# Reordering of scores against transposes in the first attention block, and a retimed step table for the second block's FFN and attention products

A Trainium2 kernel in raw Bass, reviewed for correctness before it was run.

## The reference

~~~python
import numpy as np
import jax
import jax.numpy as jnp
def _softmax(x, axis=-1):
    return jax.nn.softmax(x, axis=axis)
def _gelu(x):
    return jax.nn.gelu(x, approximate=True)
def _silu(x):
    return jax.nn.silu(x)
def _sigmoid(x):
    return jax.nn.sigmoid(x)
def _layernorm(x, axis=-1, eps=1e-05):
    m = jnp.mean(x, axis=axis, keepdims=True)
    v = jnp.var(x, axis=axis, keepdims=True)
    return (x - m) / jnp.sqrt(v + eps)
def _scatter_add(tgt, idx, src, axis=0):
    return tgt.at[idx].add(src)
def _segment_sum(src, seg, n):
    return jax.ops.segment_sum(src, seg, n)
kernel_name = 'mk_hybrid_d1_jaxref_r4_74d2f4'
def setup_inputs(seed: int=0):
    np.random.seed(seed)
    _w = jnp.asarray
    def _L0_attn_a_setup():
        import jax, jax.numpy as jnp
        import numpy as np
        import math
        INPUT_WIDTH = 256
        KEY_WIDTH = 64
        VALUE_WIDTH = 64
        NUM_HEADS = 16
        key = jax.random.key(seed)
        k_x, k_q, k_k, k_v, k_p = jax.random.split(key, 5)
        n, s = (2, 512)
        scale = 1.0 / math.sqrt(INPUT_WIDTH)
        X = jax.random.normal(k_x, (n, s, INPUT_WIDTH), dtype=jnp.float32)
        Wq = jax.random.uniform(k_q, (INPUT_WIDTH, NUM_HEADS * KEY_WIDTH), jnp.float32, -scale, scale)
        Wk = jax.random.uniform(k_k, (INPUT_WIDTH, NUM_HEADS * KEY_WIDTH), jnp.float32, -scale, scale)
        Wv = jax.random.uniform(k_v, (INPUT_WIDTH, NUM_HEADS * VALUE_WIDTH), jnp.float32, -scale, scale)
        p_scale = 1.0 / math.sqrt(NUM_HEADS * VALUE_WIDTH)
        Wpost = jax.random.uniform(k_p, (NUM_HEADS * VALUE_WIDTH, INPUT_WIDTH), jnp.float32, -p_scale, p_scale)
        return {'X': X, 'Wq': Wq, 'Wk': Wk, 'Wv': Wv, 'Wpost': Wpost}
    _L0_attn_a_in = _L0_attn_a_setup()
    def _L0_attn_b_setup():
        import jax, jax.numpy as jnp
        import numpy as np
        NUM_HEADS = 16
        EMBED_DIM = 256
        HEAD_DIM = EMBED_DIM // NUM_HEADS
        ROPE_BASE = 10000.0
        def _split_heads(x):
            B, T, _ = x.shape
            return x.reshape(B, T, NUM_HEADS, HEAD_DIM).transpose(0, 2, 1, 3)
        def _rope(q, k):
            T = q.shape[-2]
            half = HEAD_DIM // 2
            dtype = q.dtype
            pos = jnp.arange(T, dtype=dtype)[:, None]
            idx = jnp.arange(half, dtype=dtype)[None, :]
            inv_freq = 1.0 / ROPE_BASE ** (idx / jnp.asarray(half, dtype))
            angles = pos * inv_freq
            sin = jnp.sin(angles)[None, None]
            cos = jnp.cos(angles)[None, None]
            def rot(x):
                x1, x2 = jnp.split(x, 2, axis=-1)
                return jnp.concatenate([x1 * cos - x2 * sin, x1 * sin + x2 * cos], axis=-1)
            return (rot(q), rot(k))
        key = jax.random.key(seed)
        ks = jax.random.split(key, 5)
        B, T, D = (2, 512, EMBED_DIM)
        s = 1.0 / np.sqrt(D)
        return {'x': jax.random.normal(ks[0], (B, T, D), jnp.float32), 'wq_w': jax.random.normal(ks[1], (D, D), jnp.float32) * s, 'wq_b': jnp.zeros((D,), jnp.float32), 'wk_w': jax.random.normal(ks[2], (D, D), jnp.float32) * s, 'wk_b': jnp.zeros((D,), jnp.float32), 'wv_w': jax.random.normal(ks[3], (D, D), jnp.float32) * s, 'wv_b': jnp.zeros((D,), jnp.float32), 'wo_w': jax.random.normal(ks[4], (D, D), jnp.float32) * s, 'wo_b': jnp.zeros((D,), jnp.float32)}
    _L0_attn_b_in = _L0_attn_b_setup()
    def _L0_ffn_setup():
        import jax, jax.numpy as jnp
        import numpy as np
        EPS = 1e-05
        def _quantize(W):
            gamma = jnp.mean(jnp.abs(W))
            return jnp.clip(jnp.round(W / (gamma + EPS)), -1.0, 1.0)
        key = jax.random.key(seed)
        k_x, k_w1, k_b1, k_w2, k_b2 = jax.random.split(key, 5)
        n_embd = 256
        d_ff = 4 * n_embd
        B, S = (4, 1024)
        bound1 = 1.0 / np.sqrt(n_embd)
        bound2 = 1.0 / np.sqrt(d_ff)
        x = jax.random.normal(k_x, (B, S, n_embd), dtype=jnp.float32)
        W1 = jax.random.uniform(k_w1, (d_ff, n_embd), jnp.float32, -bound1, bound1)
        b1 = jax.random.uniform(k_b1, (d_ff,), jnp.float32, -bound1, bound1)
        W2 = jax.random.uniform(k_w2, (n_embd, d_ff), jnp.float32, -bound2, bound2)
        b2 = jax.random.uniform(k_b2, (n_embd,), jnp.float32, -bound2, bound2)
        return {'x': x, 'W1': W1, 'b1': b1, 'W2': W2, 'b2': b2}
    _L0_ffn_in = _L0_ffn_setup()
    _d = {'L0_attn_a_X': _L0_attn_a_in['X'], 'L0_attn_a_Wq': _L0_attn_a_in['Wq'], 'L0_attn_a_Wk': _L0_attn_a_in['Wk'], 'L0_attn_a_Wv': _L0_attn_a_in['Wv'], 'L0_attn_a_Wpost': _L0_attn_a_in['Wpost'], 'L0_attn_b_wq_w': _L0_attn_b_in['wq_w'], 'L0_attn_b_wq_b': _L0_attn_b_in['wq_b'], 'L0_attn_b_wk_w': _L0_attn_b_in['wk_w'], 'L0_attn_b_wk_b': _L0_attn_b_in['wk_b'], 'L0_attn_b_wv_w': _L0_attn_b_in['wv_w'], 'L0_attn_b_wv_b': _L0_attn_b_in['wv_b'], 'L0_attn_b_wo_w': _L0_attn_b_in['wo_w'], 'L0_attn_b_wo_b': _L0_attn_b_in['wo_b'], 'L0_ffn_W1': _L0_ffn_in['W1'], 'L0_ffn_b1': _L0_ffn_in['b1'], 'L0_ffn_W2': _L0_ffn_in['W2'], 'L0_ffn_b2': _L0_ffn_in['b2']}
    _x0 = _d['L0_attn_a_X']
    _d['L0_attn_a_X'] = jax.random.normal(jax.random.fold_in(jax.random.key(seed), 1), (16, 512, 256), dtype=_x0.dtype)
    del _x0
    return _d
def reference(L0_attn_a_X, L0_attn_a_Wq, L0_attn_a_Wk, L0_attn_a_Wv, L0_attn_a_Wpost, L0_attn_b_wq_w, L0_attn_b_wq_b, L0_attn_b_wk_w, L0_attn_b_wk_b, L0_attn_b_wv_w, L0_attn_b_wv_b, L0_attn_b_wo_w, L0_attn_b_wo_b, L0_ffn_W1, L0_ffn_b1, L0_ffn_W2, L0_ffn_b2):
    def _L0_attn_a_ref(X, Wq, Wk, Wv, Wpost):
        import jax, jax.numpy as jnp
        import numpy as np
        import math
        INPUT_WIDTH = 256
        KEY_WIDTH = 64
        VALUE_WIDTH = 64
        NUM_HEADS = 16
        n, s, _ = X.shape
        Q = (X @ Wq).reshape(n, s, NUM_HEADS, KEY_WIDTH)
        K = (X @ Wk).reshape(n, s, NUM_HEADS, KEY_WIDTH)
        V = (X @ Wv).reshape(n, s, NUM_HEADS, VALUE_WIDTH)
        inv_sqrt_d = 1.0 / math.sqrt(KEY_WIDTH)
        raw_attn = jnp.einsum('bshe,bthe->bsth', Q, K * inv_sqrt_d)
        attn = jax.nn.softmax(raw_attn, axis=2)
        A = jnp.einsum('bsth,bthe->bshe', attn, V).reshape(n, s, NUM_HEADS * VALUE_WIDTH)
        A = jax.nn.gelu(A, approximate=False)
        P = A @ Wpost
        return X + P
    def _L0_attn_b_ref(x, wq_w, wq_b, wk_w, wk_b, wv_w, wv_b, wo_w, wo_b):
        import jax, jax.numpy as jnp
        import numpy as np
        NUM_HEADS = 16
        EMBED_DIM = 256
        HEAD_DIM = EMBED_DIM // NUM_HEADS
        ROPE_BASE = 10000.0
        def _split_heads(x):
            B, T, _ = x.shape
            return x.reshape(B, T, NUM_HEADS, HEAD_DIM).transpose(0, 2, 1, 3)
        def _rope(q, k):
            T = q.shape[-2]
            half = HEAD_DIM // 2
            dtype = q.dtype
            pos = jnp.arange(T, dtype=dtype)[:, None]
            idx = jnp.arange(half, dtype=dtype)[None, :]
            inv_freq = 1.0 / ROPE_BASE ** (idx / jnp.asarray(half, dtype))
            angles = pos * inv_freq
            sin = jnp.sin(angles)[None, None]
            cos = jnp.cos(angles)[None, None]
            def rot(x):
                x1, x2 = jnp.split(x, 2, axis=-1)
                return jnp.concatenate([x1 * cos - x2 * sin, x1 * sin + x2 * cos], axis=-1)
            return (rot(q), rot(k))
        B, T, D = x.shape
        q = _split_heads(x @ wq_w + wq_b)
        k = _split_heads(x @ wk_w + wk_b)
        v = _split_heads(x @ wv_w + wv_b)
        q, k = _rope(q, k)
        scale = HEAD_DIM ** (-0.5)
        logits = jnp.einsum('bhqd,bhkd->bhqk', q, k) * scale
        attn = jax.nn.softmax(logits, axis=-1)
        y = jnp.einsum('bhqk,bhkd->bhqd', attn, v)
        y = y.transpose(0, 2, 1, 3).reshape(B, T, D)
        return y @ wo_w + wo_b
    def _L0_ffn_ref(x, W1, b1, W2, b2):
        import jax, jax.numpy as jnp
        import numpy as np
        EPS = 1e-05
        def _quantize(W):
            gamma = jnp.mean(jnp.abs(W))
            return jnp.clip(jnp.round(W / (gamma + EPS)), -1.0, 1.0)
        Wq1 = _quantize(W1)
        Wq2 = _quantize(W2)
        h = jax.nn.relu(jnp.einsum('bsd,fd->bsf', x, Wq1) + b1)
        out = jnp.einsum('bsf,df->bsd', h, Wq2) + b2
        return out
    x = L0_attn_a_X
    x = x + _L0_attn_a_ref(_layernorm(x, axis=-1), L0_attn_a_Wq, L0_attn_a_Wk, L0_attn_a_Wv, L0_attn_a_Wpost)
    x = x + _L0_ffn_ref(_layernorm(x, axis=-1), L0_ffn_W1, L0_ffn_b1, L0_ffn_W2, L0_ffn_b2)
    x = x + _L0_attn_b_ref(_layernorm(x, axis=-1), L0_attn_b_wq_w, L0_attn_b_wq_b, L0_attn_b_wk_w, L0_attn_b_wk_b, L0_attn_b_wv_w, L0_attn_b_wv_b, L0_attn_b_wo_w, L0_attn_b_wo_b)
    x = x + _L0_ffn_ref(_layernorm(x, axis=-1), L0_ffn_W1, L0_ffn_b1, L0_ffn_W2, L0_ffn_b2)
    return x
_drawn_inputs = setup_inputs
def setup_inputs(seed=0):
    import zlib
    import numpy as np
    out = dict(_drawn_inputs(seed))
    spreads = {'L0_attn_b_wq_b': (0.0, 0.8),
     'L0_attn_b_wk_b': (0.0, 0.8),
     'L0_attn_b_wv_b': (0.0, 2.0),
     'L0_attn_b_wo_b': (0.0, 2.0)}
    factors = {'L0_attn_a_Wq': 8.0,
     'L0_attn_a_Wk': 8.0,
     'L0_attn_a_Wv': 8.0,
     'L0_attn_a_Wpost': 8.0,
     'L0_attn_b_wq_w': 8.0,
     'L0_attn_b_wk_w': 8.0,
     'L0_attn_b_wv_w': 8.0,
     'L0_attn_b_wo_w': 8.0,
     'L0_ffn_b1': 8.0,
     'L0_ffn_b2': 200.0}
    for name, (base, spread) in spreads.items():
        noise = np.random.default_rng([zlib.crc32(name.encode()), seed]).standard_normal(out[name].shape)
        drawn = base * np.exp(spread * noise) if base else spread * noise
        out[name] = jnp.asarray(drawn.astype(out[name].dtype))
    for name, factor in factors.items():
        out[name] = (out[name] * factor).astype(out[name].dtype)
    return out
~~~

## The kernel before

This version passed the check below.

Parts that the change does not touch are left out, as marked.

~~~python
import concourse.bass as bass
from concourse import mybir
from contextlib import ExitStack
def hybrid_block_kernel(nc, X, WQ, WK, WV, WPOST, WB, BQK, BV, WO, BO, W1T, B1, W2T, B2, COS, SIN, X1, OUT):
    F32, F32R = mybir.dt.float32, mybir.dt.float32r
    ALU = mybir.AluOpType
    ACT = mybir.ActivationFunctionType
    AX = mybir.AxisListType
    P = 128
    BATCH, S, D = X.shape
    TB = S // P
    KT = D // P
    DA = WQ.shape[1]
    H = 16
    HA = DA // H
    HB = D // H
    PAIRS = H // 2
    FF = W1T.shape[1]
    FT = FF // P
    QUADS = H // 4
    EPS = 1e-5
    SCALE_A = float(HA) ** -0.5
    SCALE_B = float(HB) ** -0.5
    UNITS = 2 * H
    HS = S // 2
    KB = 1024
    ctx = ExitStack()
    with ctx:
        arena = ctx.enter_context(nc.sbuf_tensor("arena", [P, 206 * KB // 4], F32))
        ARENA = nc.lookup_mloc(arena).addr
# ... lines 31 to 106 left out
        def ps(name, shape):
            return ctx.enter_context(nc.psum_tensor(name, shape, F32))
# ... lines 109 to 114 left out
        def sem(name):
            h = ctx.enter_context(nc.semaphore(name))
# ... lines 117 to 217 left out
        UNITS_ALL = BATCH * UNITS
        XT, QK_FIRST, VALUE_SLOTS = -9, -7, ((-6, -5, -2, -1), (3, 3, 7, 15))
        POST = ((27, 31), (42, 43))
        STATS, AGGREGATE, POWER, NORMALISE = (-16, -15), -14, -14, (-12, -11)
        RESIDUAL, LOAD_X, SAVE_X, STACK_FIRST = 13, -19, 44, -5
        GELUS = (19, 35)
        HIGHS, LOWS = ((20, 20, 21, 21), (36, 36, 37, 37)), ((20, 21, 22, 23), (36, 37, 38, 39))
        FIRST, LAST = -20, UNITS_ALL + 13
# ... lines 226 to 239 left out
        for slot in range(FIRST, LAST):
            if 0 <= slot < UNITS_ALL:
                fill_of["turn", 0, slot], fill_of["turn", 1, slot] = fills, fills + 1
                fills += 2
# ... lines 244 to 257 left out
        with nc.Block() as block:
# ... lines 259 to 291 left out
            def _(pool):
# ... lines 293 to 306 left out
                for slot in range(FIRST, LAST):
                    if 0 <= slot + 1 < UNITS_ALL:
                        normalise_exps(slot + 1)
                    for n in pairs_at(LOWS, slot):
# ... lines 311 to 318 left out
            def _(pe):
                mm = nc.tensor.matmul
                def scores(u):
                    n, half, h = u // 4, u // 2 % 2, u % 2
                    if u % 4 == 0:
# ... lines 324 to 335 left out
                    for part in range(2):
                        fill = fill_of["turn", part, u]
                        if fill >= 3:
                            wait_emptied(pe, fill - 3)
                        for t in (2 * part, 2 * part + 1):
                            for j in range(2):
                                c = (t % 2) * HS + j * P
                                last = nc.tensor.transpose(bank(fill)[:, c:c + P], e_a[:, u % 3, j, t * P:(t + 1) * P], ident[:, :])
                        last.then_inc(bank_filled[fill % 3], 1)
                def values(n):
                    s, p = n // PAIRS, n % PAIRS
                    for part in range(2):
                        wait_emptied(pe, fill_of["turn", part, 4 * n + 3])
                    if n:
                        pe.wait_ge(copied, n)
                    if p % 4 == 0:
                        for tok in range(TB):
                            wait_emptied(pe, fill_of["v", p // 4, tok, s])
                    for half in range(2):
                        for t in range(TB):
                            for h in range(2):
                                c = (2 * p + h) * HA
                                last = mm(ps_o[HA * h:HA * (h + 1), half * HS:(half + 1) * HS], v_a[:, t, c:c + HA],
                                          et_a[:, (4 * n + 2 * half + h) % 5, t, :], start=(t == 0), stop=(t == TB - 1))
                    last.then_inc(values_done, 1)
                def product(todo):
                    kind, a, b, s = todo
                    fill = fill_of[todo]
                    if fill >= 3:
                        wait_emptied(pe, fill - 3)
                    if kind == "x":
                        pe.wait_ge(xn_ready, TB * (s + 1))
                        for t in range(TB):
                            last = nc.tensor.transpose(bank(fill)[:, t * P:(t + 1) * P], xn_a[:, t, a * P:(a + 1) * P], ident[:, :])
                    elif kind == "qk":
                        if a == 0 and b == 0:
                            for k in range(KT):
                                wait_emptied(pe, fill_of["x", k, 0, s])
                        last = feature_major(bank(fill), xh_a, xl_a, wa_hi, wa_lo, b * DA + a * P)
                    elif kind == "v":
                        last = token_major(bank(fill), xh_a, xl_a, wa_hi, wa_lo, b, 2 * DA + a * S, S)
                    else:
                        pe.wait_ge(parts_ready, PAIRS * s + 4 * a + 4)
                        for t in (2 * b, 2 * b + 1):
                            for k in range(4):
                                p = 4 * a + k
                                parts = parts_of(PAIRS * s + p)
                                for m, (part, w) in enumerate(((0, wpost_hi), (0, wpost_lo), (1, wpost_hi))):
                                    last = mm(bank(fill)[:, (t % 2) * D:(t % 2 + 1) * D], parts[:, part, t * P:(t + 1) * P],
                                              w[:, p, :], start=(k == 0 and m == 0), stop=(k == 3 and m == 2))
                    last.then_inc(bank_filled[fill % 3], 1)
                for slot in range(FIRST, LAST):
                    if 0 <= slot < UNITS_ALL:
                        transposes(slot)
                    if 0 <= slot + 2 < UNITS_ALL:
                        scores(slot + 2)
                    if slot % 4 == 0 and 1 <= slot // 4 <= PAIRS * BATCH:
                        values(slot // 4 - 1)
                    for todo in todo_of.get(slot, []):
                        product(todo)
            @block.scalar
            def _(act):
                def exps(u):
                    act.wait_ge(max_done, u + 1)
                    if u >= 3:
                        wait_filled(act, fill_of["turn", 1, u - 3])
                    for j in range(2):
                        ins = nc.scalar.activation(e_a[:, u % 3, j, :], ps_s[:, 2 * (u % 2) + j, :], ACT.Exp,
                                                   bias=neg_max[:, u % 4, j:j + 1], accum_out=sums[:, u % 4, j:j + 1])
                    ins.then_inc(exp_done, 1)
                def copy_turned(u):
                    fill = fill_of["turn", 1, u]
                    wait_filled(act, fill)
                    if u >= 5:
                        act.wait_ge(values_done, (u - 5) // 4 + 1)
                    emptied(nc.scalar.activation(et_a[:, u % 5, 2:4, :].rearrange("p t s -> p (t s)"), bank(fill), ACT.Copy), fill)
                def high(todo):
                    kind, a, b, s = todo
                    fill = fill_of[todo]
                    if kind == "x":
                        wait_filled(act, fill)
                        nc.scalar.activation(xh_a[:, a, :], bank(fill), ACT.Copy).then_inc(xh_ready, 1)
                    elif kind == "qk":
                        n = PAIRS * s + a
                        wait_filled(act, fill)
                        if b == 0 and n >= 2:
                            act.wait_ge(stacked[n % 2], n // 2 * 6 * 16)
                        nc.scalar.activation(raw_a[:, n % 2, 2 * b, :], bank(fill), ACT.Copy, scale=SCALE_A if b == 0 else 1.0)\
                            .then_inc(hi_ready, 1)
                    elif kind == "v" and value_copy[a][b] == "act":
                        wait_filled(act, fill)
                        if s:
                            act.wait_ge(values_done, PAIRS * (s - 1) + 4 * a + 4)
                        emptied(nc.scalar.activation(v_a[:, b, a * S:(a + 1) * S], bank(fill), ACT.Copy), fill)
                def gelu(n):
                    act.wait_ge(copied, n + 1)
                    nc.scalar.activation(heads_a[:, n % 6, :], heads_a[:, n % 6, :], ACT.Gelu).then_inc(gelu_done, 1)
                for slot in range(FIRST, LAST):
                    for todo in todo_of.get(slot - 1, []):
                        high(todo)
                    if 0 <= slot < UNITS_ALL:
                        copy_turned(slot)
                    if 0 <= slot + 2 < UNITS_ALL:
                        exps(slot + 2)
                    for s in range(BATCH):
                        if slot - UNITS * s in GELUS:
                            first = PAIRS * s + 4 * GELUS.index(slot - UNITS * s)
                            for n in range(first, first + 4):
                                gelu(n)
            @block.vector
            def _(dve):
# ... lines 447 to 463 left out
                def normalise(s, first):
# ... lines 465 to 467 left out
                    for t in (first, first + 1):
                        nc.vector.tensor_scalar(xn_a[:, t, :], x_of(s)[:, t, :], mean_var[:, t, 0:1], rstd[:, t:t + 1],
                                                ALU.subtract, ALU.mult).then_inc(xn_ready, 1)
                def unit_max(u):
                    dve.wait_ge(qk_done, u + 1)
                    nc.vector.reduce_max(neg_max[:, u % 4, :], ps_s[:, 2 * (u % 2):2 * (u % 2) + 2, :], AX.X, negate=True)\
                        .then_inc(max_done, 1)
                def invert(u):
                    dve.wait_ge(exp_done, u + 1)
                    if u >= 4:
                        dve.wait_ge(e_normed, u - 3)
                    nc.vector.reciprocal(recip[:, u % 4, :], sums[:, u % 4, :]).then_inc(recip_ready, 1)
                def copy_turned(u):
                    fill = fill_of["turn", 0, u]
                    wait_filled(dve, fill)
                    if u >= 5:
                        dve.wait_ge(values_done, (u - 5) // 4 + 1)
                    emptied(nc.vector.tensor_copy(et_a[:, u % 5, 0:2, :].rearrange("p t s -> p (t s)"), bank(fill)), fill)
                def low(todo):
                    kind, a, b, s = todo
                    fill = fill_of[todo]
                    if kind == "x":
                        dve.wait_ge(xh_ready, KT * s + a + 1)
                        emptied(nc.vector.tensor_tensor(xl_a[:, a, :], bank(fill), xh_a[:, a, :], ALU.subtract), fill)
                    elif kind == "qk":
                        n = PAIRS * s + a
                        dve.wait_ge(hi_ready, 2 * n + b + 1)
                        ins = nc.vector.scalar_tensor_tensor(raw_a[:, n % 2, 2 * b + 1, :], bank(fill), SCALE_A if b == 0 else 1.0,
                                                             raw_a[:, n % 2, 2 * b, :], ALU.mult, ALU.subtract)
                        emptied(ins, fill)
                    elif kind == "v" and value_copy[a][b] == "dve":
                        wait_filled(dve, fill)
                        if s:
                            dve.wait_ge(values_done, PAIRS * (s - 1) + 4 * a + 4)
                        emptied(nc.vector.tensor_copy(v_a[:, b, a * S:(a + 1) * S], bank(fill)), fill)
                    elif kind == "post":
                        wait_filled(dve, fill)
                        dve.wait_ge(res_ready, s + 1)
                        x = x_of(s)[:, 2 * b:2 * b + 2, :]
                        emptied(nc.vector.tensor_tensor(x, x, bank(fill).rearrange("p (t d) -> p t d", d=D), ALU.add), fill)
                def copy_values(n):
                    dve.wait_ge(values_done, n + 1)
                    if n >= 6:
                        dve.wait_ge(parts_ready, n - 5)
                    nc.vector.tensor_copy(heads_a[:, n % 6, :], ps_o[:, :]).then_inc(copied, 1)
                def heads_to_high(n):
                    dve.wait_ge(gelu_done, n + 1)
                    if n >= 4:
                        wait_filled(dve, fill_of["post", (n - 4) % PAIRS // 4, 1, (n - 4) // PAIRS])
                    nc.vector.tensor_copy(parts_of(n)[:, 0, :], heads_a[:, n % 6, :]).then_inc(heads_high, 1)
                for slot in range(FIRST, LAST):
                    if 0 <= slot + 1 < UNITS_ALL:
                        invert(slot + 1)
                    for todo in todo_of.get(slot - 1, []):
                        low(todo)
                    if 0 <= slot < UNITS_ALL:
                        copy_turned(slot)
                    if 0 <= slot + 2 < UNITS_ALL:
                        unit_max(slot + 2)
                    if (slot - 1) % 4 == 0 and 1 <= (slot - 1) // 4 <= PAIRS * BATCH:
                        copy_values((slot - 1) // 4 - 1)
                    for n in pairs_at(HIGHS, slot):
                        heads_to_high(n)
                    for s in range(BATCH):
                        r = slot - UNITS * s
                        if r in STATS:
                            statistics(s, 2 * STATS.index(r))
                        if r == AGGREGATE:
                            aggregate(s)
                        if r in NORMALISE:
                            normalise(s, 2 * NORMALISE.index(r))
        next_block()
        with nc.Block() as block:
            @block.sync
            def _(sp):
                sp.dma_start(w1_raw[:, :, :], W1T.rearrange("(k p) n -> p k n", p=P)).then_inc(matrix_in[0], 16)
                sp.dma_start(w2_raw[:, :, :], W2T.rearrange("(k p) n -> p k n", p=P)).then_inc(matrix_in[1], 16)
                sp.dma_start(wb_raw[:, :, :], WB.rearrange("(k p) n -> p k n", p=P)).then_inc(matrix_in[2], 16)
                sp.dma_start(cos[:, :], COS).then_inc(weights_in, 16)
                sp.dma_start(sin[:, :], SIN).then_inc(weights_in, 16)
                sp.dma_start(bqk_raw[:, :], BQK).then_inc(weights_in, 16)
                sp.dma_start(b1[:, :], B1).then_inc(weights_in, 16)
                for rows, src in ((bv_rows, BV), (bo_rows, BO), (b2_rows, B2)):
                    sp.dma_start(rows[:, :], src.to_broadcast([P, D])).then_inc(weights_in, 16)
                sp.wait_ge(consts_set, 1)
                for j in range(4):
                    sp.dma_start(wo[32 * j:32 * j + HB, :, :], WO[j]).then_inc(weights_in, 16)
                sp.wait_ge(weights_in, 11 * 16)
            @block.gpsimd
            def _(pool):
                nc.gpsimd.memset(wo[:, :, :], 0.0).then_inc(consts_set, 1)
                nc.gpsimd.memset(ones[:, :], 1.0).then_inc(consts_set, 1)
                nc.gpsimd.memset(k_stack[:, :, :].bitcast(F32), 1.0)
                nc.gpsimd.memset(v_b[:, :, :, :, :], 1.0)
            @block.tensor
            def _(pe):
                pe.wait_ge(consts_set, 2)
                pe.wait_ge(abs_summed, 2)
                nc.tensor.matmul(ps_m[:, 0:2], ones[:, :], abs_sum[:, :], start=True, stop=True).then_inc(gamma_summed, 1)
            @block.vector
            def _(dve):
                steps = [0]
                def link(ins):
                    steps[0] += 1
                    ins.then_inc(dve_step, 1)
                    dve.wait_ge(dve_step, steps[0])
                dve.wait_ge(matrix_in[0], 16)
                nc.vector.tensor_reduce(abs_sum[:, 0:1], w1_raw[:, :, :].rearrange("p k n -> p (k n)"), AX.X, ALU.add,
                                        apply_absolute_value=True).then_inc(abs_summed, 1)
                dve.wait_ge(matrix_in[1], 16)
                nc.vector.tensor_reduce(abs_sum[:, 1:2], w2_raw[:, :, :].rearrange("p k n -> p (k n)"), AX.X, ALU.add,
                                        apply_absolute_value=True).then_inc(abs_summed, 1)
                dve.wait_ge(matrix_in[2], 16)
                link(nc.vector.tensor_copy(wb_hi[:, :, :], wb_raw[:, :, :]))
                nc.vector.tensor_tensor(wb_lo[:, :, :], wb_raw[:, :, :], wb_hi[:, :, :], ALU.subtract)
                dve.wait_ge(weights_in, 11 * 16)
                nc.vector.tensor_scalar(bqk[:, 0:2], bqk_raw[:, 0:2], SCALE_B, None, ALU.mult)
                nc.vector.tensor_copy(bqk[:, 2:4], bqk_raw[:, 2:4])
                dve.wait_ge(gamma_summed, 1)
                link(nc.vector.tensor_scalar(gamma[:, :], ps_m[:, 0:2], 1.0 / (D * FF), EPS, ALU.mult, ALU.add))
                link(nc.vector.tensor_scalar(half_gamma[:, 0, :], gamma[:, :], 0.5, None, ALU.mult))
                link(nc.vector.tensor_scalar(half_gamma[:, 1, :], gamma[:, :], -0.5, None, ALU.mult))
                for i, (raw, w) in enumerate(((w1_raw, w1), (w2_raw, w2))):
                    flat = raw[:, :, :].rearrange("p k n -> p (k n)")
                    link(nc.vector.tensor_scalar(below[:, :], flat, half_gamma[:, 1, i:i + 1], None, ALU.is_lt))
                    link(nc.vector.scalar_tensor_tensor(w[:, :, :].rearrange("p k n -> p (k n)"), flat,
                                                        half_gamma[:, 0, i:i + 1], below[:, :],
                                                        ALU.is_gt, ALU.subtract))
        next_block()
        L = 11
        UNITS_ALL = BATCH * UNITS
        XT0, UP0 = (-87.5, -86.5), (-84.5, -84, -83, -81.5, -80, -79, -77.5, -76)
        DOWN0, XTB = (-73.5, -71.5, -69.5, -67.5), (-43.5, -42.5)
        QK, VB = (-41.5, -40, -38, -36), (-34, -33.5, -24, -23.8)
        WO1, XT1 = (96.5, 98.5, 100.5, 102.5), (126.5, 127.5)
        UP1, DOWN1 = (128, 129, 130.5, 132, 133, 134.5, 136.5, 138.5), (140.5, 142.5, 144.5, 146.5)
        NORM = {"ffn0": (-104, -102, -99, -95, -94), "attn": (-70, -66, -65, -62, -61), "ffn1": (108, 110, 112, 116, 117)}
        BIAS = {"ffn0": -88, "attn": -59, "ffn1": 119}
        ROTATE, HIGHS, LOWS = (-39, -37, -35, -34, -32, -30), (-34, -33, -29, -28), (-33, -32, -28, -27)
        STACK = (-18, -16, -11, -9, 5, 7, 21, 23)
        SLOT = 2 * UNITS
        FIRST, LAST = -60, UNITS_ALL + 76
        plan = []
        for s in range(BATCH):
            plan += [(XT0[k], "transpose", "ffn0", k, s) for k in range(KT)]
            plan += [(UP0[f], "up", "ffn0", f, s) for f in range(FT)]
            plan += [(DOWN0[t], "down", "ffn0", t, s) for t in range(TB)]
            plan += [(XTB[k], "transpose", "attn", k, s) for k in range(KT)]
            plan += [(QK[j], "qk", "attn", j, s) for j in range(4)]
            plan += [(VB[t], "v", "attn", t, s) for t in range(TB)]
            plan += [(8 * p + 9.25, "max", "attn", p, s) for p in range(PAIRS)]
            plan += [(16 * g + 41.5, "sum", "attn", g, s) for g in range(QUADS)]
            plan += [(16 * g + 45.5, "recip", "attn", g, s) for g in range(QUADS)]
            plan += [(WO1[t], "wo", "ffn1", t, s) for t in range(TB)]
            plan += [(XT1[k], "transpose", "ffn1", k, s) for k in range(KT)]
            plan += [(UP1[f], "up", "ffn1", f, s) for f in range(FT)]
            plan += [(DOWN1[t], "down", "ffn1", t, s) for t in range(TB)]
        plan = sorted((SLOT * s + at_step, kind, part, i, s) for at_step, kind, part, i, s in plan)
        steps_of, fill_of, fills = {}, {}, 0
        for at_step, kind, part, i, s in plan:
            if kind in ("wo", "down", "v") and i % 2 == 1:
                fill = fill_of[kind, part, i - 1, s]
            else:
                fill, fills = fills, fills + 1
            fill_of[kind, part, i, s] = fill
            steps_of.setdefault(int(at_step // 1), []).append((kind, part, i, s, fill))
        norms = sorted((SLOT * s + NORM[part][0], part, s) for s in range(BATCH) for part in NORM)
        nth_norm = {(part, s): n for n, (_, part, s) in enumerate(norms)}
        norm_steps = {}
        for _, part, s in norms:
            for piece in range(5):
                norm_steps.setdefault(SLOT * s + NORM[part][piece], []).append((piece, part, s))
        nth_up = {(part, i, s): n for n, (_, kind, part, i, s) in enumerate(x for x in plan if x[1] == "up")}
        x_of = {"ffn0": x_ahead, "attn": x_ahead, "ffn1": x_before}
        def last_use(s, pair):
            return UNITS * s + 8 * (pair // 2) + 6 + pair % 2 + 1
        with nc.Block() as block:
            @block.sync
            def _(sp):
                def load_ahead(s):
                    if s:
                        sp.wait_ge(x_saved, 16 * s)
                    sp.dma_start(x_ahead[:, :, :], X1[s, :, :].rearrange("(t p) d -> p t d", p=P)).then_inc(x_in, 16)
                def save_ahead(s):
                    sp.wait_ge(biased, nth_norm["attn", s] + 1)
                    sp.dma_start(X1[s, :, :].rearrange("(t p) d -> p t d", p=P), x_ahead[:, :, :]).then_inc(x_saved, 16)
                def load_before(s):
                    sp.wait_ge(x_saved, 16 * (s + 1))
                    if s:
                        sp.wait_ge(x_out, 16 * s)
                    sp.dma_start(x_before[:, :, :], X1[s, :, :].rearrange("(t p) d -> p t d", p=P)).then_inc(before_in, 16)
                def save_before(s):
                    for t in (1, TB - 1):
                        wait_emptied(sp, fill_of["down", "ffn1", t, s])
                    sp.dma_start(OUT[s, :, :].rearrange("(t p) d -> p t d", p=P), x_before[:, :, :]).then_inc(x_out, 16)
                def stack(s, pair):
                    sp.wait_ge(roped, 4 * (s + 1))
                    if s:
                        sp.wait_ge(st_done, last_use(s - 1, pair))
                    for h in range(2):
                        lanes = slice(8 * (2 * pair + h), 8 * (2 * pair + h) + 8)
                        row = 64 * h
                        q, k = q_stack[:, :, :].bitcast(F32), k_stack[:, :, :].bitcast(F32)
                        q_parts, k_parts = roped_q[:, :, :, :].bitcast(F32), roped_k[:, :, :, :].bitcast(F32)
                        sp.dma_start(q[row:row + 32, pair, :], q_parts[lanes, :, :, :].rearrange("p a b s -> p (a b) s"))\
                            .then_inc(b_stacked[pair], 16)
                        sp.dma_start(q[row + 32:row + 48, pair, :], q_parts[lanes, 0, :, :]).then_inc(b_stacked[pair], 16)
                        sp.dma_start(k[row:row + 32, pair, :], k_parts[lanes, 0:2, :, :].rearrange("p a b s -> p (a b) s"))\
                            .then_inc(b_stacked[pair], 16)
                        sp.dma_start(k[row + 32:row + 48, pair, :], k_parts[lanes, 2, :, :]).then_inc(b_stacked[pair], 16)
                def max_rows(s, pair):
                    wait_emptied(sp, fill_of["max", "attn", pair, s])
                    for part in range(2):
                        sp.dma_start(q_stack[48 + part:P:64, pair, :].bitcast(F32), m_rows[0:8, pair % 2, part, :].bitcast(F32))\
                            .then_inc(max_in[pair], 16)
                for step in range(2 * FIRST, 2 * LAST):
                    for s in range(BATCH):
                        r = step - SLOT * s
                        if r == -116:
                            load_ahead(s)
                        if r == -56:
                            save_ahead(s)
                        if r in STACK:
                            stack(s, STACK.index(r))
                        if r >= 12 and (r - 12) % 8 == 0 and (r - 12) // 8 < PAIRS:
                            max_rows(s, (r - 12) // 8)
                        if r == 85:
                            load_before(s)
                        if r == 148:
                            save_before(s)
                sp.wait_ge(x_out, 16 * BATCH)
            @block.gpsimd
            def _(pool):
                def inverse_deviation(part, s):
                    pool.wait_ge(var_ready, nth_norm[part, s] + 1)
                    nc.gpsimd.tensor_tensor(rstd[:, :], rstd[:, :], minus_half[:, :], ALU.pow).then_inc(rstd_ready, 1)
                def add_bias(part, s):
                    pool.wait_ge(xn_ready, TB * (nth_norm[part, s] + 1))
                    nc.gpsimd.tensor_tensor(x_of[part][:, :, :], x_of[part][:, :, :],
                                            rows_of(bo_rows if part == "attn" else b2_rows), ALU.add).then_inc(biased, 1)
                def hidden_low(part, i, s):
                    n = nth_up[part, i, s]
                    pool.wait_ge(hi_copied, n + 1)
                    nc.gpsimd.tensor_tensor(h_lo[:, i, :], h32[:, n % 4, :], h_hi[:, i, :], ALU.subtract).then_inc(h_split, 1)
                def rotate(n, s):
                    i, piece = n // 3, n % 3
                    if piece < 2:
                        wait_emptied(pool, fill_of["qk", "attn", 2 * i + piece, s])
                        half = qk_flat[i][:, piece, :]
                        for m, table in ((0, (cos, sin)[piece]), (2, (sin, cos)[piece])):
                            nc.gpsimd.tensor_tensor(rot[i][:, m + piece, :], half, table[:, :], ALU.mult).then_inc(rope_step, 1)
                    else:
                        pool.wait_ge(rope_step, 8 * s + 4 * i + 4)
                        for m, op in ((0, ALU.subtract), (2, ALU.add)):
                            nc.gpsimd.tensor_tensor(rot[i][:, m, :], rot[i][:, m, :], rot[i][:, m + 1, :], op).then_inc(turned, 1)
                for step in range(2 * FIRST, 2 * LAST):
                    for kind, part, i, s, fill in steps_of.get(step - 3, []):
                        if kind == "up":
                            hidden_low(part, i, s)
                    for piece, part, s in norm_steps.get(step - 1, []):
                        if piece == 2:
                            inverse_deviation(part, s)
                    for s in range(BATCH):
                        r = step - SLOT * s
                        for part in NORM:
                            if r == BIAS[part]:
                                add_bias(part, s)
                        if r in ROTATE:
                            rotate(ROTATE.index(r), s)
            @block.tensor
            def _(pe):
                mm = nc.tensor.matmul
                def scores(u):
                    s, pair, block_ = u // UNITS, u % UNITS // 4, u % 4
                    if block_ == 0:
                        pe.wait_ge(b_stacked[pair], 8 * 16 * (s + 1))
                    if u:
                        pe.wait_ge(max_done, u)
                    for h in range(2):
                        rows = slice(64 * h, 64 * h + 48)
                        last = mm(ps_s[:, h, :], q_stack[rows, pair, block_ * P:(block_ + 1) * P], k_stack[rows, pair, :],
# ... lines 749 to 762 left out
                def values(w):
# ... lines 764 to 767 left out
                    if keys == 0 and quad == 0:
                        for t in (1, TB - 1):
                            wait_emptied(pe, fill_of["v", "attn", t, s])
                    for h in range(4):
                        last = mm(ps_o[32 * h:32 * (h + 1), :], v_b[:, s % 2, keys, 4 * quad + h, :], et[:, (2 * w + h // 2) % 5, h % 2, :],
                                  start=(keys == 0), stop=(keys == TB - 1))
                    last.then_inc(values_done, 1)
                def product(kind, part, i, s, fill):
# ... lines 776 to 782 left out
                    if kind == "wo":
                        if i == 0:
                            for g in range(QUADS):
                                wait_emptied(pe, fill_of["recip", "attn", g, s])
                        for g in range(QUADS):
                            last = mm(half, heads_b[:, g, tokens], wo[:, g, :], start=(g == 0), stop=(g == QUADS - 1))
# ... lines 789 to 824 left out
                for u in range(FIRST, LAST):
                    if 0 <= u < UNITS_ALL:
                        scores(u)
                    if 0 <= u - L < UNITS_ALL:
                        turned_scores(u - L)
                    if (u - L) % 2 == 0 and 0 <= (u - L) // 2 - 1 < UNITS_ALL // 2:
                        values((u - L) // 2 - 1)
                    for step in (2 * u, 2 * u + 1):
# ... lines 833 to 835 left out
            def _(act):
# ... lines 837 to 842 left out
                def copy_values(n):
                    act.wait_ge(values_done, 4 * n + 4)
                    if n >= 2:
                        wait_emptied(act, fill_of["recip", "attn", (n - 2) % QUADS, (n - 2) // QUADS])
                    nc.scalar.activation(weighted[:, n % 2, :], ps_o[:, :], ACT.Copy).then_inc(copied, 1)
                def empty(kind, part, i, s, fill):
# ... lines 849 to 866 left out
                def hidden_high(part, i, s, fill):
                    n = nth_up[part, i, s]
                    wait_emptied(act, fill)
                    if i == 0:
                        done = s if part == "ffn0" else min(s + 3, BATCH)
                        if done:
                            act.wait_ge(roped, 4 * done)
                    nc.scalar.activation(h_hi[:, i, :], h32[:, n % 4, :], ACT.Copy).then_inc(hi_copied, 1)
                def widen(i, s, fill):
                    wait_emptied(act, fill)
                    if s or i:
                        wait_filled(act, fill_of["recip", "attn", (i - 1) % QUADS, s - (i == 0)])
                    src = recip_b[:, i % 2, :, :].rearrange("p t (h o) -> p t h o", o=1)
                    nc.scalar.activation(recip_wide[:, :, :, :], src.to_broadcast([P, TB, 4, 32]), ACT.Copy).then_inc(widened, 1)
# ... lines 881 to 891 left out
                for step in range(2 * FIRST, 2 * LAST):
# ... lines 893 to 900 left out
                    for s in range(BATCH):
# ... lines 902 to 905 left out
                        if r >= 40 and (r - 40) % 16 == 0 and (r - 40) // 16 < QUADS:
                            copy_values(QUADS * s + (r - 40) // 16)
                    if step % 2 == 0 and 0 <= step // 2 - L < UNITS_ALL:
                        exps(step // 2 - L)
            @block.vector
            def _(dve):
# ... lines 912 to 916 left out
                def statistics(part, s, t):
                    if part == "ffn0":
                        dve.wait_ge(x_in, 16 * (s + 1))
                    else:
                        kind, of = ("down", "ffn0") if part == "attn" else ("wo", "ffn1")
                        wait_emptied(dve, fill_of[kind, of, t, s])
                    for t in (t, t + 1):
# ... lines 924 to 936 left out
                def parts_low(i, half, s):
# ... lines 938 to 940 left out
                    nc.vector.tensor_tensor(low, rot[i][:, 2 * half, :], high, ALU.subtract).then_inc(roped, 1)
                def unit_max(u):
                    dve.wait_ge(qk_done, u + 1)
                    nc.vector.reduce_max(max_b[:, u // 4 % 2, :, u % 4], ps_s[:, 0:2, :], AX.X, negate=True)\
# ... lines 945 to 977 left out
                for step in range(2 * FIRST, 2 * LAST):
# ... lines 979 to 989 left out
                    for s in range(BATCH):
                        r = step - SLOT * s
                        if r in LOWS:
                            n = LOWS.index(r)
                            parts_low(n // 2, n % 2, s)
                    if step % 2 == 0 and 0 <= step // 2 < UNITS_ALL:
                        unit_max(step // 2)
def kernel(**inputs):
    import numpy as np
# ... lines 999 to 1006 left out
    cos = np.ascontiguousarray(np.tile(np.cos(angles).astype(np.float32).T, (16, 1)))
    sin = np.ascontiguousarray(np.tile(np.sin(angles).astype(np.float32).T, (16, 1)))
# ... lines 1009 to 1022 left out
    args = [nc.dram_tensor(name, a.shape, mybir.dt.from_np(a.dtype), kind="ExternalInput").ap()
            for name, a in arrays.items()]
    x1 = nc.dram_tensor("X1", arrays["X"].shape, mybir.dt.float32, kind="Internal").ap()
    out = nc.dram_tensor("OUT", arrays["X"].shape, mybir.dt.float32, kind="ExternalOutput").ap()
# ... lines 1027 to 1030 left out
~~~

## The change

In the first attention, the tensor engine now issues the scores of unit `slot + 2` before the transposes of unit `slot`, and the vector engine takes their maximum before it copies the turned tiles. The exponentials of the coming unit can therefore start sooner. In the second block the step table is moved: transposes come earlier than the products that need them, the value projection is drawn together, and the output and down projections are spread out. The norm pieces, bias adds, saves and loads follow so that each engine meets its operands later than they are produced.

~~~diff
--- before.py
+++ after.py
@@ -384,12 +384,12 @@
                                     last = mm(bank(fill)[:, (t % 2) * D:(t % 2 + 1) * D], parts[:, part, t * P:(t + 1) * P],
                                               w[:, p, :], start=(k == 0 and m == 0), stop=(k == 3 and m == 2))
                     last.then_inc(bank_filled[fill % 3], 1)
                 for slot in range(FIRST, LAST):
+                    if 0 <= slot + 2 < UNITS_ALL:
+                        scores(slot + 2)
                     if 0 <= slot < UNITS_ALL:
                         transposes(slot)
-                    if 0 <= slot + 2 < UNITS_ALL:
-                        scores(slot + 2)
                     if slot % 4 == 0 and 1 <= slot // 4 <= PAIRS * BATCH:
                         values(slot // 4 - 1)
                     for todo in todo_of.get(slot, []):
                         product(todo)
@@ -519,12 +519,12 @@
                     if 0 <= slot + 1 < UNITS_ALL:
                         invert(slot + 1)
                     for todo in todo_of.get(slot - 1, []):
                         low(todo)
+                    if 0 <= slot + 2 < UNITS_ALL:
+                        unit_max(slot + 2)
                     if 0 <= slot < UNITS_ALL:
                         copy_turned(slot)
-                    if 0 <= slot + 2 < UNITS_ALL:
-                        unit_max(slot + 2)
                     if (slot - 1) % 4 == 0 and 1 <= (slot - 1) // 4 <= PAIRS * BATCH:
                         copy_values((slot - 1) // 4 - 1)
                     for n in pairs_at(HIGHS, slot):
                         heads_to_high(n)
@@ -595,15 +595,15 @@
                                                         ALU.is_gt, ALU.subtract))
         next_block()
         L = 11
         UNITS_ALL = BATCH * UNITS
-        XT0, UP0 = (-87.5, -86.5), (-84.5, -84, -83, -81.5, -80, -79, -77.5, -76)
-        DOWN0, XTB = (-73.5, -71.5, -69.5, -67.5), (-43.5, -42.5)
-        QK, VB = (-41.5, -40, -38, -36), (-34, -33.5, -24, -23.8)
-        WO1, XT1 = (96.5, 98.5, 100.5, 102.5), (126.5, 127.5)
-        UP1, DOWN1 = (128, 129, 130.5, 132, 133, 134.5, 136.5, 138.5), (140.5, 142.5, 144.5, 146.5)
-        NORM = {"ffn0": (-104, -102, -99, -95, -94), "attn": (-70, -66, -65, -62, -61), "ffn1": (108, 110, 112, 116, 117)}
-        BIAS = {"ffn0": -88, "attn": -59, "ffn1": 119}
+        XT0, UP0 = (-89.8, -88.8), (-83.9, -83, -81.5, -80, -79, -77.5, -76, -75)
+        DOWN0, XTB = (-73.5, -71.5, -67.5, -65.5), (-45.8, -44.8)
+        QK, VB = (-41.5, -40, -38, -36), (-34, -33.5, -31.6, -31.1)
+        WO1, XT1 = (98.5, 100.5, 104.5, 106.5), (122.1, 123.1)
+        UP1, DOWN1 = (128, 129, 130.5, 132, 133, 134.5, 136.5, 138.5), (140.5, 142.5, 144.5, 148.5)
+        NORM = {"ffn0": (-104, -102, -99, -95, -94), "attn": (-70, -64, -63, -60, -59), "ffn1": (108, 110, 112, 116, 117)}
+        BIAS = {"ffn0": -88, "attn": -57, "ffn1": 119}
         ROTATE, HIGHS, LOWS = (-39, -37, -35, -34, -32, -30), (-34, -33, -29, -28), (-33, -32, -28, -27)
         STACK = (-18, -16, -11, -9, 5, 7, 21, 23)
         SLOT = 2 * UNITS
         FIRST, LAST = -60, UNITS_ALL + 76
@@ -684,17 +684,17 @@
                     for s in range(BATCH):
                         r = step - SLOT * s
                         if r == -116:
                             load_ahead(s)
-                        if r == -56:
+                        if r == -54:
                             save_ahead(s)
                         if r in STACK:
                             stack(s, STACK.index(r))
                         if r >= 12 and (r - 12) % 8 == 0 and (r - 12) // 8 < PAIRS:
                             max_rows(s, (r - 12) // 8)
-                        if r == 85:
+                        if r == 89:
                             load_before(s)
-                        if r == 148:
+                        if r == 152:
                             save_before(s)
                 sp.wait_ge(x_out, 16 * BATCH)
             @block.gpsimd
             def _(pool):
~~~

## The check

The check is the build for the chip, then a run in the instruction-level simulator with its race detector on. The run must end, and the outputs must be finite and agree with the reference within bounds. The ways it can end:

A. it passes
B. a data race: two accesses to the same memory (SBUF, PSUM or DRAM) that nothing orders, a PSUM bank conflict among them
C. a semaphore race: a wait that different increments can meet, or an increment or clear that is not ordered with a wait and can change what the wait sees
D. deadlock or hang: instructions wait on each other for ever, whether the build finds the cycle, the simulator stops, or the run times out
E. NaN or inf turns up in an output or on the way
F. wrong values: finite, but they differ from the reference by more than the check allows
G. a read of memory that was never written or still holds another tile's data, or an access out of bounds
H. the build refuses the kernel: no space, an operand or instruction that the hardware rules do not allow, or a check of the builder such as low-precision accumulation
I. the chip stops the program with an error

## The review, before the run

**First block, new order.** PE and DVE are swapped in the same way. `unit_max(slot + 2)` waits for `scores(slot + 2)`, which PE now issues before `transposes(slot)`.
- ACT's `exps(slot)` belongs to its iteration `slot - 2`, so the bank-reuse dependency of `scores(slot + 2)` points backwards and no cycle appears.
- Scores take no fill number, so the order of turns and products over `bank_filled` is unchanged.
- `e_a` reuse is held by `wait_filled(act, fill_of["turn", 1, u - 3])`, and `et_a` by `values_done`.
- One risk remains. The wait of `scores` on `exp_done` is in omitted lines. If it were absent, the old order would have supplied it through `transposes`, and the swap would expose a race on `ps_s`.

**x_ahead.** The save of s-1 falls at 64s-118 and the load of s at 64s-116, so sync issues them in the right order. Bias at -57 follows normalise at -59, and the save waits on `biased`. Safe.

**x_before.** The save of s-1 falls at 64s+88 and the load of s at 64s+89. The last down product is at 148, before 152. Safe.

**Norm order.** First pieces modulo 64 are 24, 44, 58 and biases are 40, 55, 71, so `nth_norm` still matches the `biased` counts. The second attn statistics piece keeps its two-step gap after DOWN0[3] (-66 to -64).

**Transposed x, if one buffer serves all three parts.** The phases do not overlap modulo 64:
- XTB 18–19, then QK and V 22.5–32.9.
- XT0 38–39, then UP0 44–53.
- XT1 58–59, then UP1 64–74.5.

**v_b.** The last `values` of s-2 is at 64s-42 and the first v product at 64s-34. Safe.

**heads_b.** The last wo is at 106.5 and the next sample's recip at 109.5, in PE order. Safe.

**Fill banks.** This is the doubtful place. The Trainium skill's PSUM page gives eight banks of 512 fp32 per partition. `ps_s` takes four, `ps_o` one, and the first block cycles fills over the remaining three (`fill % 3`, `wait_emptied(pe, fill - 3)`). In the second block `scores` uses `ps_s[:, 0:2]`, the turned scores for two heads need two more banks, and `ps_o` is in use, so again three remain.

Down, wo and v products share one fill per pair: `fill = fill_of[kind, part, i - 1, s]`. That bank can be emptied only after the odd product. At most two new fills may therefore start between the halves of a pair. A third needs the same bank, and PE would wait for an emptying that depends on a product later in its own stream.

New fills between the halves, modulo 64:
- DOWN0 54.5/56.5: none. 60.5/62.5: recip, one.
- WO1 34.5/36.5: none. 40.5/42.5: max 41.25 and sum 41.5, two, just legal.
- V: none in either pair.
- DOWN1 12.5/14.5: recip 13.5, one.
- DOWN1 16.5/20.5: max 17.25, XTB 18.2, XTB 19.2. **Three.**

In the old table the last pair was 16.5/18.5 with XTB at 20.5 and 21.5, so only the max lay between.

In absolute steps for s=0:
1. DOWN1[2] takes fill f at 144.5.
2. The max of sample 2 takes f+1 at 145.25.
3. XTB[0] of sample 3 takes f+2 at 146.2.
4. XTB[1] takes f+3 at 147.2 and must wait until f is emptied.
5. DOWN1[3], which completes f, stands at 148.5 behind that wait.

PE executes in program order. DVE and ACT then wait for fills and scores that never come, and sync stops at `save_before(0)`. Nothing else can increment that bank's emptied count.

The least trusted place is DOWN1's last pair, `144.5, 148.5`, against XTB `-45.8, -44.8`. The only escape is a fourth fill bank in the omitted lines, for which PSUM has no room.

Chances: A 7%, B 5%, C 1%, D 84%, E 0.5%, F 1%, G 0.5%, H 0.5%, I 0.5%.

Forecast: D.

## The result

The version deadlocked.

~~~text
DeadlockException: Deadlock detected!
simulate(): machine quiescent with 19 timeline(s) still parked — deadlock:
  core 0 I-29481: parked on SemWait { wait: SyncWait { sync_type: semaphore, id: 136, ant_name: Some("st_done"), wait_mode: sem_ge_imm, wait_value: Some(64), wait_reg: None }, receive_overhead_ns: 0 }
  core 0 I-31172: parked on SemWait { wait: SyncWait { sync_type: semaphore, id: 121, ant_name: Some("bank_freed0"), wait_mode: sem_ge_imm, wait_value: Some(41), wait_reg: None }, receive_overhead_ns: 35 }
  core 0 I-31173: parked on DeviceAcquire { device: Engine { engine: Pool, component: WAIT_STAGE }, role: OTHER, parts: DeviceParts { mask: 65535, mode: 0 } }
  core 0 I-31175: parked on DeviceAcquire { device: Engine { engine: Pool, component: WAIT_STAGE }, role: OTHER, parts: DeviceParts { mask: 65535, mode: 0 } }
  core 0 I-31176: parked on DeviceAcquire { device: Engine { engine: Pool, component: WAIT_STAGE }, role: OTHER, parts: DeviceParts { mask: 65535, mode: 0 } }
  core 0 I-31178: parked on DeviceAcquire { device: Engine { engine: Pool, component: WAIT_STAGE }, role: OTHER, parts: DeviceParts { mask: 65535, mode: 0 } }
  core 0 I-31179: parked on DeviceAcquire { device: Engine { engine: Pool, component: WAIT_STAGE }, role: OTHER, parts: DeviceParts { mask: 65535, mode: 0 } }
  core 0 I-31181: parked on DeviceAcquire { device: Engine { engine: Pool, component: WAIT_STAGE }, role: OTHER, parts: DeviceParts { mask: 65535, mode: 0 } }
  core 0 I-31183: parked on DeviceAcquire { device: Engine { engine: Pool, component: WAIT_STAGE }, role: OTHER, parts: DeviceParts { mask: 65535, mode: 0 } }
  core 0 I-31184: parked on DeviceAcquire { device: Engine { engine: Pool, component: WAIT_STAGE }, role: OTHER, parts: DeviceParts { mask: 65535, mode: 0 } }
  core 0 I-31190: parked on DeviceAcquire { device: Engine { engine: Pool, component: ISSUE_QUEUE }, role: OTHER, parts: DeviceParts { mask: 65535, mode: 0 } }
  core 0 I-33603: parked on SemWait { wait: SyncWait { sync_type: semaphore, id: 123, ant_name: Some("bank_freed2"), wait_mode: sem_ge_imm, wait_value: Some(39), wait_reg: None }, receive_overhead_ns: 12 }
  core 0 I-43989: parked on SemWait { wait: SyncWait { sync_type: semaphore, id: 120, ant_name: Some("bank_filled2"), wait_mode: sem_ge_imm, wait_value: Some(40), wait_reg: None }, receive_overhead_ns: 8 }
  core 0 I-43991: parked on DeviceAcquire { device: Engine { engine: Activation, component: WAIT_STAGE }, role: OTHER, parts: DeviceParts { mask: 65535, mode: 
~~~

## The repair

A later version passed the same check. Against the failing version:

~~~diff
--- before.py
+++ after.py
@@ -591,22 +591,22 @@
                     flat = raw[:, :, :].rearrange("p k n -> p (k n)")
                     link(nc.vector.tensor_scalar(below[:, :], flat, half_gamma[:, 1, i:i + 1], None, ALU.is_lt))
                     link(nc.vector.scalar_tensor_tensor(w[:, :, :].rearrange("p k n -> p (k n)"), flat,
                                                         half_gamma[:, 0, i:i + 1], below[:, :],
                                                         ALU.is_gt, ALU.subtract))
         next_block()
         L = 11
         UNITS_ALL = BATCH * UNITS
         XT0, UP0 = (-89.8, -88.8), (-83.9, -83, -81.5, -80, -79, -77.5, -76, -75)
-        DOWN0, XTB = (-73.5, -71.5, -67.5, -65.5), (-45.8, -44.8)
+        DOWN0, XTB = (-73.5, -71.5, -67.5, -65.5), (-47.9, -46.9)
         QK, VB = (-41.5, -40, -38, -36), (-34, -33.5, -31.6, -31.1)
         WO1, XT1 = (98.5, 100.5, 104.5, 106.5), (122.1, 123.1)
-        UP1, DOWN1 = (128, 129, 130.5, 132, 133, 134.5, 136.5, 138.5), (140.5, 142.5, 144.5, 148.5)
+        UP1, DOWN1 = (128, 129, 130.5, 132, 133, 134.5, 136.5, 138.5), (140.5, 142.5, 146.5, 148.5)
         NORM = {"ffn0": (-104, -102, -99, -95, -94), "attn": (-70, -64, -63, -60, -59), "ffn1": (108, 110, 112, 116, 117)}
         BIAS = {"ffn0": -88, "attn": -57, "ffn1": 119}
         ROTATE, HIGHS, LOWS = (-39, -37, -35, -34, -32, -30), (-34, -33, -29, -28), (-33, -32, -28, -27)
         STACK = (-18, -16, -11, -9, 5, 7, 21, 23)
         SLOT = 2 * UNITS
         FIRST, LAST = -60, UNITS_ALL + 76
         plan = []
         for s in range(BATCH):
             plan += [(XT0[k], "transpose", "ffn0", k, s) for k in range(KT)]
~~~

## Why

**The rule.** PE writes product banks in plan order. `down`, `wo` and `v` products share one fill per pair through `fill = fill_of[kind, part, i - 1, s]`. Such a bank is handed back once, after the odd product; `save_before` accordingly waits only for t 1 and 3. The tool's `bank_freed0` and `bank_freed2`, ids 121 and 123, agree with three banks. A third new fill between the two halves of a pair therefore needs the bank that the pair still holds.

**The change.** These lines break the rule together:
- `DOWN0, XTB = (-73.5, -71.5, -67.5, -65.5), (-45.8, -44.8)`
- `(140.5, 142.5, 144.5, 148.5)` for `DOWN1`

Either edit alone would have stayed legal by the same count (not run). The earlier `XTB` with the old 146.5 leaves two fills inside the pair. The old `XTB` with 148.5 leaves one, because at the tie of 148.5 "down" sorts before "transpose".

**Counting the fills.** One sample takes 50 fills. Before the first `qk` of sample 3, at step 192 - 41.5 = 150.5, the plan holds 50 fills of sample 0, 34 of sample 1, 22 of sample 2 and 14 of sample 3. That is 120, so the last fills are:

| Fill | Bank | Product | Step |
|---|---|---|---|
| 116 | 2 | DOWN1[2], sample 0 | 144.5 |
| 117 | 0 | max of pair 1, sample 2 | 145.25 |
| 118 | 1 | XTB[0], sample 3 | 146.2 |
| 119 | 2 | XTB[1], sample 3 | 147.2 |
| 116 again | 2 | DOWN1[3], sample 0 | 148.5 |
| 120 | 0 | QK[0], sample 3 | 150.5 |

**Waiter and holder.** In PE's stream XTB[1] at step 147 stands before DOWN1[3] at step 148. XTB[1] needs fill 116 emptied, which is the 39th freeing of bank 2. That freeing needs DOWN1[3], which PE has not reached. The cycle closes within PE's own program order.

**The message fits these numbers.**
- `bank_freed2` >= 39 is PE before fill 119 (116 // 3 + 1 = 39).
- `bank_filled2` >= 40 is the Activation engine waiting for fill 119.
- `bank_freed0` >= 41 is Pool, in `rotate(0, 3)`, waiting for fill 120.
- `st_done` >= 64 equals `last_use(1, 7)`, so it is the wait in `stack(2, 7)` at step 151. PE stopped in its iteration u = 73, after `turned_scores(62)`, so the count would stand at 63.

**The repair.** `XTB` moves to `(-47.9, -46.9)`, steps 144.1 and 145.1 in this trip, and DOWN1[2] moves to 146.5. Both transposes and the max now start before the pair opens, and no new fill lies between 146.5 and 148.5. This removes the cycle rather than silencing the check.

By the same count either move alone would suffice. `XTB` alone leaves two fills between 144.5 and 148.5, and DOWN1[2] alone leaves one between 146.5 and 148.5. Neither was run alone.

The swaps in the first block, the norm, bias, `WO1`, `XT1` and `UP1` times and the sync steps are unchanged in the version that passed. They have nothing to do with this fault.

**Not settled.** The lines of `product` that wait for the banks in the second block, and the readers' lines that free them, are left out. Their shape is inferred from the matching counts. The message is cut off before any Vector entry.

## On a chip

A chip would hang too: the semaphore wait stands in the tensor engine's stream ahead of the product that would let it be met, and the skill's TensorE page has matmuls run in program order. This rests on the code and that page; no chip run is shown.

## The review in hindsight

The forecast was right. The deciding step was to turn `fill = fill_of[kind, part, i - 1, s]` into a limit of two new fills between the halves of a pair, and then to count every pair modulo 64. That count singled out DOWN1's last pair with max, XTB and XTB inside it.

The absolute trace for sample 0 named the same four products that the count above numbers 116 to 119, and the awaited semaphore values fit the first and the last of them. The number of banks was argued from PSUM space, since the second block's bank lines are left out, and the tool's names agree with three.

One detail was wrong. The review said "sync stops at `save_before(0)`". `save_before(0)` is at step 152, but `stack(2, 7)` comes at 128 + 23 = 151 and waits for `st_done` to reach 64. PE cannot supply that, so sync parks one step earlier. Walking the sync loop as PE's stream was walked would have shown it. The cycle does not depend on this.

## What to carry to other kernels

When products share a rotating bank in halves, count the new fills that start between the first and the last half, including those of other samples in the pipeline. With three banks at most two may lie between. After a table of step times is retuned, recount every such pair modulo the period, since two moves that are each legal can together put one fill too many inside. When a deadlock is reported, turn each awaited bank count back into a fill number and place it in the engine's program order.
